# A change to a kernel

A Trainium2 kernel in raw Bass. Each change is traced through the code before it is run; then its result is given, and at the end why.

## The inputs

From the reference program:

~~~python
kernel_name = 'mk_macaron_d1_jaxref_r4_77d11f'
_drawn_inputs = setup_inputs
def setup_inputs(seed: int=0):
    np.random.seed(seed)
    _w = jnp.asarray
    def _L0_attn_setup():
        import jax, jax.numpy as jnp
        import numpy as np
        D_MODEL = 512
        N_HEAD = 16
        HEAD_DIM = D_MODEL // N_HEAD
        SCALE = 1.0 / HEAD_DIM ** 0.5
        key = jax.random.key(seed)
        kx, kq, kk, kv, ko = jax.random.split(key, 5)
        std = 1.0 / np.sqrt(D_MODEL)
        return {'x': jax.random.normal(kx, (2, 512, D_MODEL), dtype=jnp.float32), 'w_q': jax.random.normal(kq, (D_MODEL, D_MODEL), dtype=jnp.float32) * std, 'w_k': jax.random.normal(kk, (D_MODEL, D_MODEL), dtype=jnp.float32) * std, 'w_v': jax.random.normal(kv, (D_MODEL, D_MODEL), dtype=jnp.float32) * std, 'w_o': jax.random.normal(ko, (D_MODEL, D_MODEL), dtype=jnp.float32) * std}
    _L0_attn_in = _L0_attn_setup()
    def _L0_ffn_setup():
        import jax, jax.numpy as jnp
        import numpy as np
        @jax.custom_vjp
        def ste_sign(x):
            return jnp.sign(x)
        def _ste_fwd(x):
            return (jnp.sign(x), None)
        def _ste_bwd(_, g):
            return (g,)
        ste_sign.defvjp(_ste_fwd, _ste_bwd)
        D_MODEL = 512
        D_HIDDEN = 2048
        key = jax.random.key(seed)
        k_x, k_up, k_dn = jax.random.split(key, 3)
        x = jax.random.normal(k_x, (2, 512, D_MODEL), dtype=jnp.float32)
        up_weight = jax.random.normal(k_up, (D_HIDDEN, D_MODEL), dtype=jnp.float32) * 0.02
        down_weight = jax.random.normal(k_dn, (D_MODEL, D_HIDDEN), dtype=jnp.float32) * 0.02
        up_scale = jnp.ones((D_HIDDEN,), dtype=jnp.float32)
        down_scale = jnp.ones((D_MODEL,), dtype=jnp.float32)
        output_scale = jnp.ones((1,), dtype=jnp.float32)
        return {'x': x, 'up_weight': up_weight, 'down_weight': down_weight, 'up_scale': up_scale, 'down_scale': down_scale, 'output_scale': output_scale}
    _L0_ffn_in = _L0_ffn_setup()
    _d = {'L0_attn_x': _L0_attn_in['x'], 'L0_attn_w_q': _L0_attn_in['w_q'], 'L0_attn_w_k': _L0_attn_in['w_k'], 'L0_attn_w_v': _L0_attn_in['w_v'], 'L0_attn_w_o': _L0_attn_in['w_o'], 'L0_ffn_up_weight': _L0_ffn_in['up_weight'], 'L0_ffn_down_weight': _L0_ffn_in['down_weight'], 'L0_ffn_up_scale': _L0_ffn_in['up_scale'], 'L0_ffn_down_scale': _L0_ffn_in['down_scale'], 'L0_ffn_output_scale': _L0_ffn_in['output_scale']}
    _x0 = _d['L0_attn_x']
    _d['L0_attn_x'] = jax.random.normal(jax.random.fold_in(jax.random.key(seed), 1), (2, 2048, 512), dtype=_x0.dtype)
    del _x0
    return _d
def setup_inputs(seed=0):
    import zlib
    import numpy as np
    out = dict(_drawn_inputs(seed))
    spreads = {'L0_ffn_up_scale': (1.0, 0.2), 'L0_ffn_down_scale': (1.0, 0.2)}
    factors = {'L0_attn_w_q': 8.0, 'L0_attn_w_k': 8.0, 'L0_attn_w_v': 8.0, 'L0_attn_w_o': 8.0}
    for name, (base, spread) in spreads.items():
        noise = np.random.default_rng([zlib.crc32(name.encode()), seed]).standard_normal(out[name].shape)
        drawn = base * np.exp(spread * noise) if base else spread * noise
        out[name] = jnp.asarray(drawn.astype(out[name].dtype))
    for name, factor in factors.items():
        out[name] = (out[name] * factor).astype(out[name].dtype)
    return out
~~~

## The kernel

This version passes the check below. Parts that the changes do not touch are left out, as marked.

~~~python
import concourse.bass as bass
from concourse import mybir
from contextlib import ExitStack
F32 = mybir.dt.float32
F32R = mybir.dt.float32r
ALU = mybir.AluOpType
ACT = mybir.ActivationFunctionType
AX = mybir.AxisListType
P = 128
BATCH, SEQ, D, HID = 2, 2048, 512, 2048
TOK = BATCH * SEQ
HEADS, HD = 16, 32
SCALE = 1.0 / HD ** 0.5
EPS = 1e-5
CH = 512
# ... lines 16 to 18 left out
KT = SEQ // P
QC = SEQ // CH
NH = BATCH * HEADS
# ... lines 22 to 29 left out
HEAD_AT = 200
def f32(ap):
    return ap.bitcast(F32)
# ... lines 33 to 36 left out
class Chip:
# ... lines 38 to 40 left out
    def sb(self, name, at, shape, dt=F32):
        return self.nc.alloc_sbuf_tensor_at(name, shape, dt, offset=BASE + int(at * KIB))
    def sem(self, name):
        return self.ctx.enter_context(self.nc.semaphore(name))
# ... lines 45 to 48 left out
class Norm:
    def __init__(self, c, ones_mean):
        self.nc, self.ones = c.nc, ones_mean
        self.sum = c.sb("norm_sum", SUM_AT, [P, CH])
        self.sum_hi, self.sum_lo = c.sb("norm_sum_hi", SUM_HI_AT, [P, CH], F32R), c.sb("norm_sum_lo", SUM_LO_AT, [P, CH], F32R)
        self.var = c.sb("norm_var", VAR_AT, [P, CH])
        self.inverse = [c.sb(f"norm_inv{i}", at, [P, CH]) for i, at in enumerate((INV_AT, TMP_AT))]
        self.cent, self.work = c.sb("norm_cent", CENT_AT, [P, DT, CH]), c.sb("norm_work", WORK_AT, [P, DT, CH])
        self.mean_ps, self.var_ps = c.bank[0], c.bank[1]
        self.dve, self.act, self.pe = c.sem("norm_dve"), c.sem("norm_act"), c.sem("norm_pe")
        self.first, self.first_squared = c.sem("norm_first"), c.sem("norm_first_squared")
    def vector(self, dve, k, N, x, lo, hi):
        if k < 5:
            self.centre(dve, k, N, x)
        elif deferred(N):
            if k < 7:
                self.split_centred(dve, k - 5, N, lo, hi)
            elif k < 11:
# ... lines 67 to 69 left out
        elif k < 9:
            self.square_sums(dve, k - 5, N, k)
        elif k < 14:
# ... lines 73 to 75 left out
    def centre(self, dve, k, N, x):
# ... lines 77 to 81 left out
        elif k == 1:
            ins = nc.vector.tensor_tensor(self.sum[:], self.work[:, 0, :], self.work[:, 1, :], ALU.add)
        elif k == 2:
            ins = nc.vector.tensor_copy(self.sum_hi[:], self.sum[:])
        elif k == 3:
            ins = nc.vector.tensor_tensor(self.sum_lo[:], self.sum[:], f32(self.sum_hi[:]), ALU.subtract)
        else:
            dve.wait_ge(self.pe, N * 2 + 1)
            mean = self.mean_ps[:].unsqueeze(1).to_broadcast([P, DT, CH])
            ins = nc.vector.tensor_tensor(self.cent[:], x, mean, ALU.subtract)
        ins.then_inc(self.dve, 1)
    def split_centred(self, dve, i, N, lo, hi):
        h = HALF[i]
        dve.wait_ge(self.act, N * NA + 1 + i)
        self.nc.vector.tensor_tensor(lo[:, h, :], self.cent[:, h, :], f32(hi[:, h, :]), ALU.subtract).then_inc(self.dve, 1)
    def square_sums(self, dve, i, N, done):
# ... lines 98 to 105 left out
        elif i == 2:
            ins = nc.vector.tensor_copy(self.sum_hi[:], self.sum[:])
        elif i == 3:
            ins = nc.vector.tensor_tensor(self.sum_lo[:], self.sum[:], f32(self.sum_hi[:]), ALU.subtract)
        ins.then_inc(self.dve, 1)
    def invert(self, dve, i, N, done, more=0):
# ... lines 112 to 117 left out
        elif i == 1:
            dve.wait_ge(self.act, N * NA + (4 if deferred(N) else 2))
            ins = nc.vector.reciprocal(inv[:], self.sum[:])
        elif i == 2:
            ins = nc.vector.scalar_tensor_tensor(tmp[:], self.var[:], -0.5, inv[:], ALU.mult, ALU.mult)
        elif i == 3:
# ... lines 124 to 127 left out
    def scale_and_split(self, dve, i, N, lo, hi):
# ... lines 129 to 134 left out
        else:
            dve.wait_ge(self.act, N * NA + i + 1)
            ins = nc.vector.tensor_tensor(lo[:, h, :], self.work[:, h, :], f32(hi[:, h, :]), ALU.subtract)
        ins.then_inc(self.dve, 1)
    def vector_first(self, dve, st):
# ... lines 140 to 149 left out
        for h in range(2):
            nc.vector.tensor_tensor(self.cent[:, HALF[h], :], x[:, HALF[h], :], mean, ALU.subtract).then_inc(self.first, 1)
        for h in range(2):
            dve.wait_ge(self.act, 1 + h)
            ins = nc.vector.tensor_tensor(st.lo[0][:, HALF[h], :], self.cent[:, HALF[h], :], f32(st.hi[0][:, HALF[h], :]), ALU.subtract)
# ... lines 155 to 177 left out
    def scalar(self, act, k, N, hi):
# ... lines 179 to 188 left out
        elif step == 1:
# ... lines 190 to 200 left out
class Stream:
    def __init__(self, c, ones_mean):
        self.x = [c.sb(f"x{i}", at, [P, DT, CH]) for i, at in enumerate((X0_AT, X1_AT))]
        self.second = c.sb("x_second_of_attention", INV_B_AT, [P, DT, CH])
        self.out = c.sb("x_out", OUT_AT, [P, DT, CH])
        self.hi = [c.sb(f"hi{i}", at, [P, DT, CH], F32R) for i, at in enumerate((HI0_AT, HI1_AT))]
        self.lo = [c.sb(f"lo{i}", at, [P, DT, CH], F32R) for i, at in enumerate((LO0_AT, LO1_AT))]
        self.norm = Norm(c, ones_mean)
        self.loaded = [c.sem(f"x_loaded{i}") for i in range(2)]
        self.stored, self.first_half = c.sem("x_stored"), c.sem("x_first_half")
# ... lines 211 to 214 left out
    def load_first(self, sp, src):
        for h, sem in ((0, self.first_half), (1, self.loaded[0])):
            sp.dma_start(self.x[0][:, HALF[h], :], chunk(src, 0)[:, HALF[h], :]).then_inc(sem, 16)
# ... lines 218 to 225 left out
class Signs:
    def __init__(self, c, tag, up_raw, down_raw, order, stages, stage_of):
        self.order = order
        self.nc, self.up_raw, self.down_raw = c.nc, up_raw, down_raw
        self.up = c.sb(f"{tag}_up_w", BIG_AT, [P, 4, DT, CH], F32R)
        self.down = c.sb(f"{tag}_down_w", BIG_AT + 32, [P, HT, D], F32R)
        self.stages, self.stage_of = stages, stage_of
        self.loaded = [c.sem(f"{tag}_sign_loaded{i}") for i in range(len(stages))]
        self.made = [c.sem(f"{tag}_sign_made{q}") for q in range(len(order))]
        self.half, self.pool_half = c.sem(f"{tag}_sign_half"), c.sem(f"{tag}_sign_pool_half")
# ... lines 236 to 254 left out
    def vector_make(self, dve, q, count):
# ... lines 256 to 259 left out
        self.nc.vector.scalar_tensor_tensor(self.piece(q), raw, 0.0, f32(self.piece(q)), ALU.is_gt, ALU.subtract).then_inc(self.made[q], 1)
    def pool_make(self, pool, q, count):
# ... lines 262 to 266 left out
        self.nc.gpsimd.tensor_tensor(self.piece(q), raw, f32(self.piece(q)), ALU.subtract).then_inc(self.made[q], 1)
class HeadOut:
    def __init__(self, c, att, sums_scr, inv_all):
        self.nc, self.att, self.sums_scr, self.inv_all = c.nc, att, sums_scr, inv_all
        self.raw, self.total = c.sb("head_raw", HEAD_AT, [P, CH]), c.sb("head_total", HEAD_AT + 2, [P, CH])
        self.tot_t, self.inv_t = c.sb("head_tot_t", HEAD_AT + 4.75, [P, KT]), c.sb("head_inv_t", HEAD_AT + 4.8125, [P, KT])
        self.out_copied, self.sums_copied = c.sem("head_out_copied"), c.sem("head_sums_copied")
        self.out_stored, self.sums_moved = c.sem("head_out_stored"), c.sem("head_sums_moved")
        self.inv_stored, self.divided = c.sem("head_inv_stored"), c.sem("head_divided")
# ... lines 276 to 279 left out
    def copy_sums(self, act, H, t_ps):
        if H > 0:
            act.wait_ge(self.sums_moved, 32 * H)
        self.nc.scalar.activation(self.total[:], t_ps[:], ACT.Copy).then_inc(self.sums_copied, 1)
    def store_out(self, sp, H):
        row, col = H % HEADS * HD, H // HEADS * SEQ
        sp.wait_ge(self.out_copied, H + 1)
        for q in range(QC):
            sp.dma_start(self.att[row:row + HD, col + q * CH:col + (q + 1) * CH],
                         self.raw[q * HD:(q + 1) * HD, :]).then_inc(self.out_stored, 16)
    def move_sums(self, sp, H):
        sp.wait_ge(self.sums_copied, H + 1)
# ... lines 292 to 295 left out
        sp.dma_start(self.tot_t[:], self.sums_scr.rearrange("a (b c) -> (a b) c", c=KT)).then_inc(self.sums_moved, 16)
    def store_inverse(self, sp, H):
        row, col = H % HEADS, H // HEADS * SEQ
        sp.wait_ge(self.divided, H + 1)
        sp.dma_start(self.inv_all[row:row + 1, col:col + SEQ].rearrange("a (b c) -> (a b) c", c=KT),
# ... lines 301 to 308 left out
class OProj:
    def __init__(self, c, st, att, wo, inv_all):
        self.nc, self.st, self.att, self.wo, self.inv_all = c.nc, st, att, wo, inv_all
        self.raw = c.sb("op_raw", RAW_AT, [P, DT, CH])
        early = (c.sb("op_inv_first", LO0_AT, [P, DT, CH]), c.sb("op_inv_second", OUT_AT, [P, DT, CH]))
        inv_b = c.sb("op_inv_b", INV_B_AT, [P, DT, CH])
        self.inv = [early[0], early[1]] + [inv_b] * (NCH - 2)
        self.loaded, self.scaled = c.sem("op_loaded"), c.sem("op_scaled")
        self.hi_done, self.lo_done = c.sem("op_hi_done"), c.sem("op_lo_done")
        self.ready, self.added = c.sem("op_ready"), c.sem("op_added")
# ... lines 319 to 332 left out
    def pool_split_lo(self, pool, m):
        pool.wait_ge(self.hi_done, m + 1)
        self.nc.gpsimd.tensor_tensor(flat(self.st.lo[m % 2][:]), flat(self.raw[:]), flat(f32(self.st.hi[m % 2][:])),
                                     ALU.subtract).then_inc(self.lo_done, 1)
# ... lines 337 to 342 left out
    def split_lo(self, dve, m):
        dve.wait_ge(self.hi_done, m + 1)
        self.nc.vector.tensor_tensor(self.st.lo[m % 2][:], self.raw[:], f32(self.st.hi[m % 2][:]),
                                     ALU.subtract).then_inc(self.lo_done, 1)
# ... lines 347 to 363 left out
class Ffn:
    def __init__(self, c, tag, N0, st, signs, x_out, vecs, oproj=None):
        self.nc, self.N0, self.st, self.signs, self.x_out, self.vecs, self.oproj = c.nc, N0, st, signs, x_out, vecs, oproj
        self.hid_hi = c.sb(f"{tag}_hid_hi", HID_HI_AT, [P, RING, CH], F32R)
        self.hid_lo = c.sb(f"{tag}_hid_lo", HID_LO_AT, [P, RING, CH], F32R)
        self.hid = c.sb(f"{tag}_hid", HID_AT, [P, RAW, CH])
        self.up_ps = [c.bank[2], c.bank[4]]
        self.down_ps = [c.bank[5], c.bank[6], c.bank[7], c.bank[3]]
        self.up_ready, self.up_read = c.sem(f"{tag}_up_ready"), c.sem(f"{tag}_up_read")
        self.hid_ready, self.hid_used = c.sem(f"{tag}_hid_ready"), c.sem(f"{tag}_hid_used")
        self.scaled, self.out_done = c.sem(f"{tag}_scaled"), c.sem(f"{tag}_out_done")
        self.last_ready, self.last_out = c.sem(f"{tag}_last_ready"), c.sem(f"{tag}_last_out")
# ... lines 376 to 403 left out
    def vector(self, dve, n, late={}, last_step=None):
        nc, st, N, oproj = self.nc, self.st, self.N0 + n, self.oproj
        dve_at, _, _, add_at = self.steps(n)
        for ht in range(HT):
# ... lines 408 to 410 left out
            nc.vector.tensor_tensor(self.hid_lo[:, ht % RING, :], self.hid[:, ht % RAW, :],
                                    f32(self.hid_hi[:, ht % RING, :]), ALU.subtract).then_inc(self.hid_ready, 1)
# ... lines 413 to 524 left out
class Qkv:
    def __init__(self, c, st, w_st, qk_parts, v_scr):
        self.nc, self.st, self.w_st, self.qk_parts, self.v_scr, self.N0 = c.nc, st, w_st, qk_parts, v_scr, NCH
        self.w_hi, self.w_lo = c.sb("qkv_w_hi", BIG_AT, [P, 3, DT, D], F32R), c.sb("qkv_w_lo", BIG_AT + 24, [P, 3, DT, D], F32R)
        self.o_hi, self.o_lo = c.sb("qkv_o_hi", BIG_AT + 48, [P, QR, CH], F32R), c.sb("qkv_o_lo", BIG_AT + 56, [P, QR, CH], F32R)
        self.o_v = c.sb("qkv_o_v", RAW_AT, [P, QR, CH])
        self.out_ps = c.bank[4:8]
        self.w_loaded, self.w_rounded, self.w_split = c.sem("qkv_w_loaded"), c.sem("qkv_w_rounded"), c.sem("qkv_w_split")
        self.out_ready, self.act_read = c.sem("qkv_out_ready"), c.sem("qkv_act_read")
        self.qk_read, self.v_read = c.sem("qkv_qk_read"), c.sem("qkv_v_read")
        self.stored = [c.sem(f"qkv_stored{i}") for i in range(QR)]
# ... lines 536 to 549 left out
    def store(self, sp, n, t):
        s = t % QR
        if t < 8:
            sp.wait_ge(self.qk_read, 8 * n + t + 1)
            rows = slice((t % 4) * P, (t % 4 + 1) * P)
            for part, src in ((0, self.o_hi), (1, self.o_lo)):
                dst = self.qk_parts[t // 4][part][rows, n * CH:(n + 1) * CH]
                sp.dma_start(dst, f32(src[:, s, :])).then_inc(self.stored[s], 16)
        else:
            sp.wait_ge(self.v_read, 4 * n + t - 8 + 1)
            row = n * CH + (t - 8) * P
            sp.dma_start(self.v_scr[row:row + P, :], self.o_v[:, s, :]).then_inc(self.stored[s], 16)
# ... lines 562 to 564 left out
    def split_lo_weights(self, dve, i):
        w, cols = W_PARTS[i]
        dve.wait_ge(self.w_rounded, i + 1)
        self.nc.vector.tensor_tensor(self.w_lo[:, w, :, cols], self.w_st[w][:, :, cols], f32(self.w_hi[:, w, :, cols]),
                                     ALU.subtract).then_inc(self.w_split, 1)
# ... lines 570 to 573 left out
    def vector(self, dve, n, t):
        s = t % QR
        if t < 8:
            dve.wait_ge(self.act_read, n * 8 + t + 1)
            self.nc.vector.tensor_tensor(self.o_lo[:, s, :], self.out_ps[s][:], f32(self.o_hi[:, s, :]),
                                         ALU.subtract).then_inc(self.qk_read, 1)
# ... lines 580 to 593 left out
    def tensor(self, pe, n, t, between=None):
# ... lines 595 to 601 left out
        elif n > 0:
            pe.wait_ge(self.v_read, 4 * (n - 1) + t + 1)
        for dt in range(DT):
            if t == 0 and dt % 2 == 0:
                st.wait_half(pe, N, dt // 2)
            for a, b in PARTS3:
                if which < 2:
                    left, right = w[a][:, which, dt, i * P:(i + 1) * P], parts[b][:, dt, :]
                else:
                    left, right = parts[b][:, dt, i * P:(i + 1) * P], w[a][:, which, dt, :]
                ins = self.nc.tensor.matmul(self.out_ps[t % QR][:], left, right,
                                            start=(dt == 0 and (a, b) == (0, 0)),
                                            stop=(dt == DT - 1 and (a, b) == (1, 0)))
            if dt == 1 and between:
                between(pe)
        ins.then_inc(self.out_ready, 1)
        pe_at = self.steps(n)[2]
        if n < NCH - 1 and t in pe_at:
            st.norm.tensor(pe, pe_at[t], N + 1)
NB = 3
KQ, KM = 3 * HD, 3 * HD + 2
LEAD = 5
PR = 8
SR, MR = 3, 4
# ... lines 626 to 637 stand in the diff
def complete(H, u):
    return group_ends(H)[u] // QC if u >= 0 else 0
def sums_after(H):
    return SUMS_AFTER if H < NH - 1 else 2
# ... lines 642 to 649 stand in the diff
def pooled(H):
    return (0, 2, 8) if H == NH - 1 else tuple(range(0, KT, 2)) + ((KT - 1,) if H < NH - 2 else ())
def moved(H):
    return (1, 3, 4, 5, 6, 7, 10, 11) if H == NH - 1 else tuple(range(1, KT - 1, 2))
LAST_AT = {0: 0, 2: 2, 4: 4, 5: 5, 6: 6, 7: 7, 8: 3, 9: 2, 10: 4, 11: 5, 12: 2, 13: 3, 14: 6, 15: 7}
def place(H, kt):
    return LAST_AT[kt] if H == NH - 1 else kt % PR
def in_place(H, kt):
    return kt in moved(H)[:CHAINS]
def direct(H):
    return tuple(kt for kt in range(KT) if kt not in pooled(H) and kt not in moved(H))
def adds_to(H, kt):
    return sum(len(pooled(h)) - 1 for h in range(H)) + max(1, pooled(H).index(kt))
def moves_to(H, kt):
    i = moved(H).index(kt)
    return sum(len(moved(h)[i % CHAINS::CHAINS]) - 1 for h in range(H)) + i // CHAINS
def all_adds(H):
    return adds_to(H, pooled(H)[-1])
def all_moves(H, x):
    return moves_to(H, moved(H)[x::CHAINS][-1])
class Attention:
    def __init__(self, c, qk_parts, v_scr, head_out, ident, ones_sum):
        self.nc, self.qk_parts, self.v_scr, self.head_out, self.ident, self.ones_sum = c.nc, qk_parts, v_scr, head_out, ident, ones_sum
        self.q_st = [c.sb(f"att_q{i}", at, [P, SEQ], F32R) for i, at in enumerate((OUT_AT, HID_LO_AT, X0_AT))]
        self.k_st = [c.sb(f"att_k{i}", at, [P, SEQ], F32R) for i, at in enumerate((HID_HI_AT, INV_B_AT, RAW_AT))]
        self.v_st = [c.sb(f"att_v{i}", at, [P, KT, HD]) for i, at in enumerate((HID_AT + 2, HID_AT, INV_AT))]
        self.prob = [c.sb(f"att_p{i}", BIG_AT + 8 * i, [P, SEQ]) for i in range(PR)]
        self.acc = [c.sb(f"att_acc{i}", at, [P, SEQ]) for i, at in enumerate((CENT_AT, HI1_AT))]
# ... lines 678 to 690 stand in the diff
        self.move_begun, self.t_ready = c.sem("att_move_begun"), c.sem("att_t_ready")
    def tile(self, H, kt):
# ... lines 693 to 700 stand in the diff
            for i, part in enumerate(((0, 0, 1), (0, 1, 0))[which]):
                sp.dma_start(f32(st[i * HD:(i + 1) * HD, :]),
                             self.qk_parts[which][part][row:row + HD, col:col + SEQ]).then_inc(self.loaded[b], 16)
        sp.dma_start(self.v_st[b][:], self.v_scr[col:col + SEQ, row:row + HD].rearrange("(t p) d -> p t d", p=P)
# ... lines 705 to 717 stand in the diff
        pool.wait_ge(self.exp_done, UNITS * H + QC * (kt + 1))
        if i == 1:
            if H >= 2:
                pool.wait_ge(self.t_ready, H - 1)
            a = self.tile(H, pooled(H)[0])
        else:
            pool.wait_ge(self.summed, adds_to(H, kt) - 1)
            a = self.acc[H % 2]
        self.nc.gpsimd.tensor_tensor(self.acc[H % 2][:], a[:], self.tile(H, kt)[:], ALU.add).then_inc(self.summed, 1)
    def move(self, pool, H, kt):
        i = moved(H).index(kt)
        x = i % CHAINS
        pool.wait_ge(self.exp_done, UNITS * H + QC * (kt + 1))
        if i // CHAINS == 1:
            pool.wait_ge(self.p_used, KT * H + moved(H)[x] + 1)
        if moves_to(H, kt) > 1:
            pool.wait_ge(self.dma_summed[x], 16 * (moves_to(H, kt) - 1))
        pool.sem_inc(self.move_begun, 1)
        self.nc.gpsimd.dma_start(self.dma_acc[H % 2][x][:], self.tile(H, kt)[:], accum_op=ALU.add).then_inc(self.dma_summed[x], 16)
    def join_chains(self, pool, H):
        for x in range(CHAINS):
            pool.wait_ge(self.dma_summed[x], 16 * all_moves(H, x))
        if H > 0:
# ... lines 741 to 747 left out
        if H > 0:
            pool.wait_ge(self.sum_joined, 16 * H)
        pool.sem_inc(self.move_begun, 1)
        self.nc.gpsimd.dma_start(self.dma_acc[H % 2][0][:], self.acc[H % 2][:], accum_op=ALU.add).then_inc(self.sum_joined, 16)
    def pool_tile(self, pool, H, kt):
        if kt in pooled(H) and kt != pooled(H)[0]:
            self.add(pool, H, kt)
        elif kt in moved(H) and not in_place(H, kt):
            self.move(pool, H, kt)
    def last_tile_taken(self, eng, q):
        H, kt = max((h, t) for h in (NH - 2, NH - 1) for t in range(KT) if not in_place(h, t) and place(h, t) == q)
        eng.wait_ge(self.p_used, KT * H + kt + 1)
        if kt in pooled(H):
            eng.wait_ge(self.summed, adds_to(H, kt))
        elif kt in moved(H):
            eng.wait_ge(self.dma_summed[moved(H).index(kt) % CHAINS], 16 * moves_to(H, kt))
    def reduce_block(self, dve, N, m, odd, qt, q):
        dve.wait_ge(self.m_ready, N + 1)
        self.nc.vector.tensor_reduce(self.row_max[odd][:, qt, q:q + 1], m[:], axis=AX.X, op=ALU.max).then_inc(self.m_read, 1)
    def first_bank(self, n):
        return self.m_ps[n % MR] if n >= FOUR_FROM else self.m_ps[2 + n % 2]
    def first_block(self, dve, n):
        self.reduce_block(dve, n, self.first_bank(n), n // UNITS, n % UNITS // QC, n % QC)
# ... lines 771 to 785 stand in the diff
            p = QC * kt + q
            if T < NH:
# ... lines 788 to 795 stand in the diff
            self.head_out.invert(dve, H - 1)
    def tile_free(self, act, H, kt):
        if in_place(H, kt):
            if H >= 2:
                act.wait_ge(self.t_ready, H - 1)
            return
        old, h = kt, H
        while h >= 0:
            old, h = (old - 1, h) if old > 0 else (KT - 1, h - 1)
            if h >= 0 and not in_place(h, old) and place(h, old) == place(H, kt):
                break
        if h < 0:
            return
        act.wait_ge(self.p_used, KT * h + old + 1)
        if old in pooled(h):
            act.wait_ge(self.summed, adds_to(h, old))
        elif old in moved(h):
            act.wait_ge(self.dma_summed[moved(h).index(old) % CHAINS], 16 * moves_to(h, old))
    def scalar_tile(self, act, H, kt):
        self.tile_free(act, H, kt)
        into = self.tile(H, kt)
        for q in range(QC):
            if H > 0 and QC * kt + q == group_ends(H)[sums_after(H)]:
                act.wait_ge(self.t_ready, H)
                self.head_out.copy_sums(act, H - 1, self.sums_bank(H - 1))
            if H > 0 and QC * kt + q == group_ends(H)[0]:
                act.wait_ge(self.p_used, KT * H)
                self.head_out.copy_out(act, H - 1, self.o_ps)
            act.wait_ge(self.s_ready, UNITS * H + QC * kt + q + 1)
            self.nc.scalar.activation(into[:, q * CH:(q + 1) * CH], self.score_bank(H, kt, q)[:], ACT.Exp,
                                      scale=SCALE).then_inc(self.exp_done, 1)
    def score_bank(self, H, kt, q):
        return (self.s_ps + self.m_ps[2:3])[q] if H == NH - 1 else self.s_ps[(UNITS * H + kt * QC + q) % SR]
    def scores(self, pe, H, kt, q):
        i = UNITS * H + kt * QC + q
        old = i - SR
        if H == NH - 1:
            old = i - QC if kt > 0 else max(x for x in range(i - q - SR, i - q) if x % SR == q % SR)
        if old >= 0:
            pe.wait_ge(self.exp_done, old + 1)
        self.nc.tensor.matmul(self.score_bank(H, kt, q)[:], self.k_st[H % NB][0:KM, kt * P:(kt + 1) * P],
                              self.q_st[H % NB][0:KM, q * CH:(q + 1) * CH], start=True, stop=True).then_inc(self.s_ready, 1)
    def maxima(self, m, T, qt, q):
        self.nc.tensor.matmul(m[:], self.q_st[T % NB][0:KQ, qt * P:(qt + 1) * P], self.k_st[T % NB][0:KQ, q * CH:(q + 1) * CH],
                              start=True, stop=True).then_inc(self.m_ready, 1)
    def first_maxima(self, pe, n):
        T = n // UNITS
        if n % UNITS == 0:
            pe.wait_ge(self.loaded[T], PER)
        if n >= FOUR_FROM + 2:
# ... lines 846 to 857 stand in the diff
            pe.wait_ge(self.head_out.out_copied, H)
        for q in range(QC):
            rows = slice(q * HD, (q + 1) * HD)
            ins = self.nc.tensor.matmul(self.o_ps[rows, :], self.v_st[H % NB][:, kt, :], self.tile(H, kt)[:, q * CH:(q + 1) * CH],
                                        start=(kt == 0), stop=(kt == KT - 1))
        if kt in direct(H):
            if kt == direct(H)[0]:
                pe.wait_ge(self.m_read, UNITS * NH)
            for q in range(QC):
                rows = slice(q * HD, (q + 1) * HD)
                ins = self.nc.tensor.matmul(self.sums_bank(H)[rows, :], self.ones_sum[:], self.tile(H, kt)[:, q * CH:(q + 1) * CH],
                                            start=(kt == direct(H)[0]), stop=False)
        ins.then_inc(self.p_used, 1)
    def sums(self, pe, H):
        out, first = self.sums_bank(H), self.dma_acc[H % 2][0]
        if all_joined(H):
            pe.wait_ge(self.sum_joined, 16 * (H + 1))
            self.ones_product(out, first, True, True).then_inc(self.t_ready, 1)
            return
        pe.wait_ge(self.summed, all_adds(H))
        self.ones_product(out, self.acc[H % 2], not direct(H), False)
        for x in range(CHAINS):
            pe.wait_ge(self.dma_summed[x], 16 * all_moves(H, x))
            ins = self.ones_product(out, self.dma_acc[H % 2][x], False, x == CHAINS - 1)
        ins.then_inc(self.t_ready, 1)
    def ones_product(self, out, tile, start, stop):
        for q in range(QC):
            rows = slice(q * HD, (q + 1) * HD)
            ins = self.nc.tensor.matmul(out[rows, :], self.ones_sum[:], tile[:, q * CH:(q + 1) * CH], start=start, stop=stop)
        return ins
    def bank_free(self, pe, H, at):
        old = at - MR
        if old == SUMS_SLOT and H == 0:
# ... lines 891 to 905 stand in the diff
        for p in range(begin, ends[u]):
            kt, q = p // QC, p % QC
            T = H + 1 + (kt + LEAD) // KT
            if kt == KT - LEAD and q == 0 and T < NH:
                pe.wait_ge(self.loaded[T % NB], PER * (T // NB + 1))
            if T < NH:
                at = slot(p)
                self.bank_free(pe, H, at)
                self.maxima(self.m_ps[m_bank(H, at)], T, (kt + LEAD) % KT, q)
            self.scores(pe, H, kt, q)
            if beside:
                beside(p - begin)
            if H == NH - 1 and u >= ALONE_FROM and q == QC - 1:
                self.out_tile(pe, H, kt - 2)
        if u == 0 and H > 0:
            for kt in range(complete(H - 1, len(group_ends(H - 1)) - 2), KT):
                self.out_tile(pe, H - 1, kt)
# ... lines 923 to 933 stand in the diff
FIRST_FROM = {}
for _n in range(4, NCH):
    for _t in range(NT):
        FIRST_FROM[_n, _t] = sum(k for at, k in FIRST_AT.items() if at < (_n, _t))
FIRST_TURN = (NCH - 1, 7)
FOUR_FROM = FIRST_FROM[NCH - 1, 0]
def macaron_kernel(nc, xT, w_qT, w_kT, w_vT, w_oT, upT, downT, up_scale, down_scale, output_scale, outT):
    ctx = ExitStack()
    with ctx:
        def const(n, shape, dt=F32):
            return ctx.enter_context(nc.sbuf_tensor(n, shape, dt))
        def dram(n, shape, dt=F32):
            return nc.dram_tensor(n, shape, dt, kind="Internal").ap()
        x1 = dram("x_after_ffn", [P, DT, TOK])
        qk_parts = [[dram(f"{n}_{part}", [D, TOK]) for part in ("hi", "lo")] for n in ("q", "k")]
        v_scr = dram("v_rows", [TOK, D])
        att_scr = dram("attention_out", [D, TOK])
        sums_scr, inv_all = dram("prob_sums", [QC, CH]), dram("prob_inverse", [HEADS, TOK])
        ones_mean = const("ones_mean", [P, P], F32R)
        ones_sum = const("ones_sum", [P, HD])
        ident = const("ident", [P, P])
        up_s, down_s, out_s = const("up_s", [P, HT]), const("down_s", [P, DT]), const("out_s", [P, 1])
        vecs = {"up": up_s, "down": down_s}
        c = Chip(nc, ctx)
        const_loaded, const_set, scale_set = c.sem("const_loaded"), c.sem("const_set"), c.sem("scale_set")
        st = Stream(c, ones_mean)
        norm = st.norm
        w_st = [c.sb(f"qkv_raw{w}", at, [P, DT, D]) for w, at in enumerate((WO_AT, WO_AT + 8, RAW_AT))]
# ... lines 962 to 965 left out
        wo = [c.sb(f"wo_{part}", WO_AT + 8 * i, [P, DT, D], F32R) for i, part in enumerate(("hi", "lo"))]
        wo_raw = c.sb("wo_raw", HI0_AT, [P, DT, D])
        wo_loaded, wo_done = c.sem("wo_loaded"), c.sem("wo_done")
        head_out = HeadOut(c, att_scr, sums_scr, inv_all)
        att = Attention(c, qk_parts, v_scr, head_out, ident, ones_sum)
        oproj = OProj(c, st, att_scr.rearrange("(t p) n -> p t n", p=P), wo, inv_all)
        stage2 = (c.sb("sign_stage", HID_HI_AT, [P, DT, CH]), st.out, norm.cent, norm.work)
        signs2 = Signs(c, "ffn2", upT, downT, order2, stage2, {0: 0, 4: 0, 1: 1, 5: 1, 3: 1, 7: 1, 2: 2, 6: 3})
        ffn2 = Ffn(c, "ffn2", 2 * NCH, st, signs2, outT, vecs, oproj)
        LAST = NH - 1
# ... lines 976 to 978 left out
        with nc.Block() as block:
            @block.sync
            def _(sp):
# ... lines 982 to 1004 left out
                for n in range(NCH):
# ... lines 1006 to 1010 left out
                    for t in range(NT):
# ... lines 1012 to 1015 left out
                        if n == 4 and t == 2:
                            qkv.all_stored(sp, 4)
                            sp.wait_ge(att.ones_set, 2)
# ... lines 1019 to 1021 left out
                        if (n, t) == FIRST_TURN:
                            att.max_rows(sp, 0)
                qkv.all_stored(sp, NCH)
                for H in range(NH):
                    if H > 0:
                        att.head_free(sp, H)
                    if H + 2 < NH:
# ... lines 1029 to 1037 left out
                    if H > 0:
                        head_out.store_out(sp, H - 1)
                    if H > 1:
                        head_out.store_inverse(sp, H - 2)
# ... lines 1042 to 1046 left out
                    if H > 0:
                        head_out.move_sums(sp, H - 1)
                    if H == LAST:
                        head_out.store_inverse(sp, H - 1)
                signs2.load(sp, 4)
                sp.wait_ge(att.t_ready, NH)
                st.load(sp, 2 * NCH + 1, x1)
                signs2.load(sp, 5)
                head_out.store_out(sp, LAST)
# ... lines 1056 to 1058 left out
                head_out.move_sums(sp, LAST)
                oproj.load(sp, 2)
                signs2.load(sp, 3)
                head_out.store_inverse(sp, LAST)
                signs2.load(sp, 7)
                sp.wait_ge(head_out.out_stored, 16 * QC * NH)
                sp.wait_ge(head_out.inv_stored, 16 * NH)
# ... lines 1066 to 1077 left out
            def _(pool):
                nc.gpsimd.memset(f32(ones_mean[:]), 1.0 / D)
                nc.gpsimd.memset(ones_sum[:], 1.0)
                nc.gpsimd.memset(ident[:], 0.0).then_inc(const_set, 1)
                pool.wait_ge(const_set, 1)
                nc.gpsimd.affine_select(out=ident[:], in_=ident[:], compare_op=ALU.not_equal, fill=1.0,
# ... lines 1084 to 1090 left out
                pool.wait_ge(att.ones_set, NB)
                for H in range(NH):
                    for kt in range(KT):
# ... lines 1094 to 1098 left out
                        if H == 1 and kt == WO_AFTER[-1] + 1:
                            pool.wait_ge(wo_done, DT)
                            nc.gpsimd.tensor_tensor(flat(wo[1][:]), flat(wo_raw[:]), flat(f32(wo[0][:])), ALU.subtract).then_inc(wo_done, 1)
# ... lines 1102 to 1108 left out
            def _(dve):
# ... lines 1110 to 1114 left out
                    def run(e):
                        for k in steps:
                            st.vector_norm(e, k, N)
                    return run
                def first_weights(e):
                    qkv.split_lo_weights(e, 0)
                    qkv.split_lo_weights(e, 1)
                for n in range(NCH):
                    late = {0: norm.vector_first_squares, 3: norm_steps(0, 11), 4: norm_steps(0, 12), 5: norm_steps(0, 13, 14, 15)}
                    ffn1.vector(dve, n, late if n == 0 else {}, first_weights if n == NCH - 1 else None)
                for i in range(2, DT):
                    qkv.split_lo_weights(dve, i)
                for n in range(NCH):
                    if n < NCH - 1:
                        st.wait_loaded(dve, NCH + n + 1)
                        for k in qkv.DVE_AT[-1]:
                            st.vector_norm(dve, k, NCH + n + 1)
                    for t in range(NT):
                        for b in range(FIRST_AT.get((n, t), 0)):
                            att.first_block(dve, FIRST_FROM[n, t] + b)
                        qkv.vector(dve, n, t)
                        if n == 0 and t in LATE_SPLIT:
                            qkv.split_lo_weights(dve, LATE_SPLIT[t])
                        if n == 0 and t == 10:
# ... lines 1139 to 1146 stand in the diff
                        if H == LAST - 1 and kt == 15:
                            st.wait_loaded(dve, 2 * NCH)
                            oproj.add(dve, 0, 0)
                        if H == LAST and kt in (1, 3, 5):
                            oproj.add(dve, 0, (kt + 1) // 2)
                        if H == LAST and kt == 5:
                            oproj.scale(dve, 1)
                        if H == LAST and kt == 3:
                            att.last_tile_taken(dve, 0)
                            signs2.vector_make(dve, 0, 1)
                        if H == LAST and kt == 6:
                            dve.wait_ge(oproj.added, DT)
                            dve.wait_ge(att.t_ready, LAST)
                            for k in range(5):
                                st.vector_norm(dve, k, 2 * NCH)
                            norm.vector_high_and_square(dve, 2 * NCH, st.lo[0][:], st.hi[0][:])
                            for k in range(7, 12):
                                st.vector_norm(dve, k, 2 * NCH)
                def first_late(e):
                    oproj.split_lo(e, 1)
                def then_late(e):
                    head_out.invert(e, LAST)
                for n in range(NCH):
                    late = ({1: first_late, 4: norm_steps(2 * NCH, 12), 5: norm_steps(2 * NCH, 13, 14, 15), 6: then_late},
# ... lines 1171 to 1173 left out
            def _(act):
# ... lines 1175 to 1190 left out
                for H in range(NH):
                    for kt in range(KT):
# ... lines 1193 to 1203 left out
                act.wait_ge(att.p_used, KT * NH)
                head_out.copy_out(act, LAST, att.o_ps)
                signs2.wait_made(act, 4)
                def sums_late(e):
                    e.wait_ge(att.t_ready, NH)
                    head_out.copy_sums(e, LAST, att.sums_bank(LAST))
                def split_late(e):
                    oproj.split_hi(e, 1)
                def tiles_late(e):
                    for x in range(CHAINS):
                        e.wait_ge(att.dma_summed[x], 16 * all_moves(LAST, x))
                late_act = {1: (sums_late, split_late, tiles_late)}
                for n in range(NCH):
                    ffn2.scalar(act, n, MAKE2 if n == 0 else None, late_act if n == 0 else {})
            @block.tensor
            def _(pe):
                pe.wait_ge(const_set, 2)
                norm.tensor(pe, 0, 0)
                for n in range(NCH):
                    ffn1.tensor(pe, n)
                pe.wait_ge(ffn1.up_read, NCH * HT)
                for n in range(NCH):
                    for t in range(NT):
                        if n == 0 and 1 <= t <= 3:
                            pe.wait_ge(ffn1.scaled, DT * (NCH - 1) + (t if t < 3 else DT))
                        first, count = FIRST_FROM.get((n, t), 0), FIRST_AT.get((n, t), 0)
                        def between(e):
                            for b in range(count // 2):
                                att.first_maxima(e, first + b)
# ... lines 1233 to 1240 stand in the diff
                    for u, end in enumerate(group_ends(H)):
                        count = end - (group_ends(H)[u - 1] if u > 0 else 0)
                        def beside(i):
                            t = u + 1 if H == LAST else 0
# ... lines 1245 to 1251 stand in the diff
                            if (H, u, i) == (LAST, 4, 3):
                                norm.tensor(pe, 0, 2 * NCH)
                            if (H, u, i) == (LAST, 7, 3):
                                norm.tensor(pe, 1, 2 * NCH)
                        att.tensor_group(pe, H, u, beside)
                for kt in range(KT - 2, KT):
                    att.out_tile(pe, LAST, kt)
                def last_sums(e):
                    att.sums(e, LAST)
                def banks_read(e):
                    e.wait_ge(head_out.out_copied, NH)
                    e.wait_ge(head_out.sums_copied, NH)
                pe.wait_ge(att.exp_done, UNITS * NH)
                pe.wait_ge(head_out.sums_copied, LAST)
                for n in range(NCH):
                    ffn2.tensor(pe, n, *((banks_read, last_sums) if n == 0 else ()))
def kernel(L0_attn_x, L0_attn_w_q, L0_attn_w_k, L0_attn_w_v, L0_attn_w_o, L0_ffn_up_weight, L0_ffn_down_weight,
           L0_ffn_up_scale, L0_ffn_down_scale, L0_ffn_output_scale):
    import numpy as np
    from concourse import bacc
    from concourse.bass_utils import run_bass_kernel_spmd
    def tiles(a):
        a = np.asarray(a)
# ... lines 1275 to 1295 left out
~~~

## The check

Each version is built for the chip and then run in the instruction-level simulator with its race detector on. The run must end, and the outputs must be finite and agree with the reference within bounds. A version can fail by a data race, a semaphore race, a deadlock, NaN or inf, wrong values, a read of memory that it has not written, or a refusal by the build. The simulator fills memory that was never written with NaN and refuses most reads of bytes that still belong to an earlier tile.

## Change 1, to the kernel above

~~~diff
--- before.py
+++ after.py
@@ -626,12 +626,14 @@
 UNITS = KT * QC
 AHEAD = LEAD * QC
 GROUP_ENDS, LAST_ENDS = (9, 18, 27, 36, 45, 54, 64), tuple(range(8, 65, 8))
-SUMS_AFTER = TURN_AFTER = 4
-SUMS_AT = TURN_AT = GROUP_ENDS[SUMS_AFTER]
-SLOTS = UNITS + 2
+SUMS_AFTER = 4
+SUMS_AT = GROUP_ENDS[SUMS_AFTER]
+SLOTS = UNITS + 1
 CHAINS = 2
 PER = 7 * 16
-NEG = 3
+NEG = 4
+TURN = 32
+NEG_LOADS = 2 * 16 * (P // TURN)
 ALONE_FROM = 3
 def group_ends(H):
     return GROUP_ENDS if H < NH - 1 else LAST_ENDS
@@ -642,8 +644,8 @@
 def all_joined(H):
     return H < NH - 2
 def slot(p):
-    return p + (p >= SUMS_AT) + (p >= TURN_AT)
-TURN_SLOT, SUMS_SLOT = TURN_AT, SUMS_AT + 1
+    return p + (p >= SUMS_AT)
+SUMS_SLOT = SUMS_AT
 AT_SLOT = {slot(p): p for p in range(UNITS)}
 def m_bank(H, at):
     return (SLOTS * H + at) % MR
@@ -678,13 +680,13 @@
         self.dma_acc = [[c.sb(f"att_dma_acc{i}_{x}", at, [P, SEQ]) for x, at in enumerate(ats)]
                         for i, ats in enumerate(((WORK_AT, SUM_AT), (LO1_AT, X1_AT)))]
         self.row_max = [c.sb(f"att_row_max{i}", HEAD_AT + 4 + 0.25 * i, [P, KT, QC]) for i in range(2)]
-        self.neg_max = c.sb("att_neg_max", HEAD_AT + 4.5, [P, KT])
-        self.neg_hi, self.neg_lo = c.sb("att_neg_hi", HEAD_AT + 5, [KT, P], F32R), c.sb("att_neg_lo", HEAD_AT + 5.5, [KT, P], F32R)
+        self.neg_max, self.neg_t = c.sb("att_neg_max", HEAD_AT + 4.5, [P, TURN]), c.sb("att_neg_t", HEAD_AT + 4.625, [P, TURN])
+        self.neg_hi, self.neg_lo = c.sb("att_neg_hi", HEAD_AT + 5, [P, TURN], F32R), c.sb("att_neg_lo", HEAD_AT + 5.5, [P, TURN], F32R)
         self.m_ps, self.s_ps, self.o_ps = c.bank[0:4], c.bank[4:7], c.bank[7]
         self.loaded = [c.sem(f"att_loaded{i}") for i in range(NB)]
         self.ones_set = c.sem("att_ones_set")
         self.m_ready, self.m_read = c.sem("att_m_ready"), c.sem("att_m_read")
-        self.neg_dve, self.neg_pe, self.neg_loaded = c.sem("att_neg_dve"), c.sem("att_neg_pe"), c.sem("att_neg_loaded")
+        self.neg_dve, self.neg_loaded = c.sem("att_neg_dve"), c.sem("att_neg_loaded")
         self.s_ready, self.exp_done, self.p_used = c.sem("att_s_ready"), c.sem("att_exp_done"), c.sem("att_p_used")
         self.summed, self.dma_summed = c.sem("att_summed"), [c.sem(f"att_dma_summed{x}") for x in range(CHAINS)]
         self.chains_joined, self.sum_joined = c.sem("att_chains_joined"), c.sem("att_sum_joined")
@@ -693,8 +695,6 @@
         return self.dma_acc[H % 2][moved(H).index(kt)] if in_place(H, kt) else self.prob[place(H, kt)]
     def sums_bank(self, H):
         return self.m_ps[3] if H >= NH - 2 else self.m_ps[m_bank(H + 1, SUMS_SLOT)]
-    def turn_bank(self, H):
-        return self.m_ps[m_bank(H, TURN_SLOT)]
     def load(self, sp, X):
         b, row, col = X % NB, X % HEADS * HD, X // HEADS * SEQ
         for which, st in ((0, self.q_st[b]), (1, self.k_st[b])):
@@ -705,13 +705,16 @@
                      ).then_inc(self.loaded[b], 16)
     def max_rows(self, sp, H):
         for r, rows in enumerate((self.neg_hi, self.neg_lo)):
-            sp.wait_ge(self.neg_dve, NEG * H + 2 + r)
-            sp.dma_start(f32(self.q_st[H % NB][KQ + r:KQ + r + 1, :].rearrange("o (t p) -> o t p", p=P)),
-                         f32(rows[:])).then_inc(self.neg_loaded, 16)
+            sp.wait_ge(self.neg_dve, NEG * H + 3 + r)
+            row = self.q_st[H % NB][KQ + r:KQ + r + 1, :].rearrange("o (t i p) -> o i t p", i=P // TURN, p=TURN)
+            for i in range(P // TURN):
+                sp.dma_start(f32(row[:, i, :, :]), f32(rows[i * TURN:i * TURN + KT, :])).then_inc(self.neg_loaded, 16)
     def head_free(self, sp, H):
         sp.wait_ge(self.s_ready, UNITS * H)
         sp.wait_ge(self.p_used, KT * H)
     def set_ones(self, b):
+        if b == 0:
+            self.nc.gpsimd.memset(self.neg_max[:], 0.0)
         self.nc.gpsimd.memset(f32(self.k_st[b][KQ:KM, :]), 1.0).then_inc(self.ones_set, 1)
     def add(self, pool, H, kt):
         i = pooled(H).index(kt)
@@ -771,15 +774,19 @@
     def negate(self, dve, H):
         dve.wait_ge(self.m_read, UNITS * (H + 1))
         if H > 0:
-            dve.wait_ge(self.neg_pe, H)
-        self.nc.vector.tensor_reduce(self.neg_max[:], self.row_max[H % 2][:], axis=AX.X, op=ALU.max, negate=True).then_inc(self.neg_dve, 1)
-    def rows_out(self, dve, H, t_ps):
-        dve.wait_ge(self.neg_pe, H + 1)
+            dve.wait_ge(self.neg_dve, NEG * H)
+        else:
+            dve.wait_ge(self.ones_set, 1)
+        self.nc.vector.tensor_reduce(self.neg_max[:, 0:KT], self.row_max[H % 2][:], axis=AX.X, op=ALU.max, negate=True).then_inc(self.neg_dve, 1)
+    def rows_out(self, dve, H):
+        dve.wait_ge(self.neg_dve, NEG * H + 1)
+        self.nc.vector.transpose(self.neg_t[:], self.neg_max[:]).then_inc(self.neg_dve, 1)
+        dve.wait_ge(self.neg_dve, NEG * H + 2)
         if H > 0:
-            dve.wait_ge(self.neg_loaded, 32 * H)
-        self.nc.vector.tensor_copy(self.neg_hi[:], t_ps[0:KT, 0:P]).then_inc(self.neg_dve, 1)
-        dve.wait_ge(self.neg_dve, NEG * H + 2)
-        self.nc.vector.tensor_tensor(self.neg_lo[:], t_ps[0:KT, 0:P], f32(self.neg_hi[:]), ALU.subtract).then_inc(self.neg_dve, 1)
+            dve.wait_ge(self.neg_loaded, NEG_LOADS * H)
+        self.nc.vector.tensor_copy(self.neg_hi[:], self.neg_t[:]).then_inc(self.neg_dve, 1)
+        dve.wait_ge(self.neg_dve, NEG * H + 3)
+        self.nc.vector.tensor_tensor(self.neg_lo[:], self.neg_t[:], f32(self.neg_hi[:]), ALU.subtract).then_inc(self.neg_dve, 1)
     def vector_tile(self, dve, H, kt):
         T = H + 1 + (kt + LEAD) // KT
         for q in range(QC):
@@ -788,8 +795,7 @@
                 self.reduce_block(dve, UNITS * (H + 1) + AHEAD + p, self.m_ps[m_bank(H, slot(p))], T % 2, (kt + LEAD) % KT, q)
             if kt == KT - LEAD and q == 0 and H + 1 < NH:
                 self.negate(dve, H + 1)
-            if p == TURN_AT - 1 and H + 1 < NH:
-                self.rows_out(dve, H + 1, self.turn_bank(H))
+                self.rows_out(dve, H + 1)
         if H > 1 and kt == 2:
             self.head_out.invert(dve, H - 2)
         if H == NH - 1 and kt == 12:
@@ -846,12 +852,7 @@
             pe.wait_ge(self.m_read, n - 3)
         elif 2 <= n < FOUR_FROM:
             pe.wait_ge(self.m_read, n - 1)
-        if n == UNITS:
-            pe.wait_ge(self.neg_dve, NEG)
         self.maxima(self.first_bank(n), T, n % UNITS // QC, n % QC)
-    def transpose_max(self, pe, H, t_ps):
-        pe.wait_ge(self.neg_dve, NEG * H + 1)
-        self.nc.tensor.transpose(t_ps[0:KT, 0:P], self.neg_max[:], self.ident[:]).then_inc(self.neg_pe, 1)
     def out_tile(self, pe, H, kt):
         pe.wait_ge(self.exp_done, UNITS * H + QC * (kt + 1))
         if kt == 0 and H > 0:
@@ -891,15 +892,13 @@
             old -= MR
         if old == SUMS_SLOT:
             pe.wait_ge(self.head_out.sums_copied, H)
-        elif old == TURN_SLOT:
-            pe.wait_ge(self.neg_dve, NEG * (H + 2))
         elif old < 0:
             pe.wait_ge(self.m_read, UNITS * (H + 1) + AHEAD + old + 1)
         else:
             pe.wait_ge(self.m_read, min(UNITS * (H + 1) + AHEAD + AT_SLOT[old] + 1, UNITS * NH))
     def tensor_group(self, pe, H, u, beside=None):
         if u == 0:
-            pe.wait_ge(self.neg_loaded, 32 * (H + 1))
+            pe.wait_ge(self.neg_loaded, NEG_LOADS * (H + 1))
             pe.wait_ge(self.ones_set, min(H + 1, NB))
         ends = group_ends(H)
         begin = ends[u - 1] if u > 0 else 0
@@ -923,11 +922,10 @@
         if H < NH - 1 or u < ALONE_FROM:
             for kt in range(complete(H, u - 2), complete(H, u - 1)):
                 self.out_tile(pe, H, kt)
-        if u == TURN_AFTER and H + 1 < NH:
-            self.bank_free(pe, H, TURN_SLOT)
-            self.transpose_max(pe, H + 1, self.turn_bank(H))
         if u == sums_after(H) and H > 0:
             self.bank_free(pe, H, SUMS_SLOT)
+            if H == NH - 1:
+                pe.wait_ge(self.head_out.sums_copied, H - 1)
             self.sums(pe, H - 1)
 FIRST_AT = {**{(4, t): 2 for t in range(8, NT)}, **{(n, t): 2 if t in (4, 11) else 1 for n in (5, 6) for t in range(NT)},
             **{(7, t): 4 for t in range(7)}, (7, 9): 6, (7, 10): 7, (7, 11): 7}
@@ -1139,8 +1137,7 @@
                             ffn1.add_input(dve, NCH - 1)
                         if (n, t) == (FIRST_TURN[0], FIRST_TURN[1] - 1):
                             att.negate(dve, 0)
-                        if (n, t) == FIRST_TURN:
-                            att.rows_out(dve, 0, att.m_ps[2])
+                            att.rows_out(dve, 0)
                 for H in range(NH):
                     for kt in range(KT):
                         att.vector_tile(dve, H, kt)
@@ -1233,8 +1230,6 @@
                         qkv.tensor(pe, n, t, between)
                         for b in range(count // 2, count):
                             att.first_maxima(pe, first + b)
-                        if (n, t) == FIRST_TURN:
-                            att.transpose_max(pe, 0, att.m_ps[2])
                 pe.wait_ge(qkv.qk_read, 8 * NCH)
                 pe.wait_ge(qkv.v_read, 4 * NCH)
                 for H in range(NH):
@@ -1245,7 +1240,6 @@
                             first = (H, end, i) == (LAST - 1, UNITS, 0)
                             if first:
                                 pe.wait_ge(att.m_read, UNITS * NH)
-                                pe.wait_ge(att.neg_dve, NEG * NH)
                                 pe.wait_ge(wo_done, DT + 1)
                             if (H, end) == (LAST - 1, UNITS) or (H == LAST and u < 3):
                                 oproj.product(pe, 0, t, range(STEPS * i // count, STEPS * (i + 1) // count))
~~~

### Trace

1. Hunks in order.
- Constants: turn slot gone, `SLOTS` 66 to 65, `NEG` 3 to 4, `TURN = 32`, `NEG_LOADS` = 2·16·4 = 128.
- `slot`: `SUMS_SLOT` = 45, was 46; alters `m_bank`, `AT_SLOT`.
- `neg_max`, `neg_t`, `neg_hi`, `neg_lo` become [128, 32]; `neg_pe` removed.
- `turn_bank` removed.
- `max_rows`: 4 DMAs per row into `q_st` partitions 96, 97.
- `set_ones`: new GpSimd memset of `neg_max`.
- `negate`, `rows_out`: VectorE transpose in SBUF; new waits.
- `vector_tile`: `rows_out` directly after `negate`.
- `first_maxima`: wait at `n == UNITS` removed; `transpose_max` removed.
- `bank_free`: turn branch removed; `tensor_group` waits `NEG_LOADS * (H + 1)`.
- PE transpose removed; new `sums_copied` wait for H = 31.
- Main: head 0's `rows_out` moves to (7, 6); PE's `neg_dve, NEG * NH` wait removed.

2. Space, bytes from `HEAD_AT`. `row_max` 4096..4608; `neg_max` 4608..4736; `neg_t` 4736..4864; `tot_t` starts at 4.75 KiB = 4864, `inv_t` 4928..4992; `neg_hi` 5120..5248; `neg_lo` 5632..5760. The ranges do not overlap.

3. Layout. The Trainium skill, "VectorE: DVE Perf Modes", states that the VectorE transpose turns each 32×32 block on its own, SBUF to SBUF. So `neg_t[32i + t, c] = neg_max[32i + c, t]`, the maximum of query t·128 + 32i + c. The destination `"o (t i p) -> o i t p"` at index i has column t·128 + i·32 + p, source `rows[32i:32i + 16, :]`, 512 elements on both sides. The mapping matches, and rows 32i+16..32i+31, from the zero padding, are never moved. Both inputs of the subtract start at partition 0.

4. First reads. The transpose reads all 32 columns of `neg_max`; columns 16..31 come only from the memset, which carries no increment. `negate(0)` waits `ones_set >= 1`, raised by the following `k_st` memset. The Trainium skill, "GPSIMD Engine Reference", gives each core its own 16 partitions in FIFO order and completes an instruction only when all eight cores are done; it warns that consecutive Pool instructions are no barrier between cores. Here no Pool instruction reads the padding, and the reader waits for the later completion. The calls of `set_ones` are left out. A detector complaint at this point stays possible but is not shown.

5. `neg_dve` counts. Head H raises it to 4H+1 (reduce), +2 (transpose), +3 (hi), +4 (lo). `negate` waits 4H, covering the previous transpose's read and, through the chain, reads of `neg_t`. `max_rows` waits 4H+3 and 4H+4. The hi copy waits `neg_loaded >= 128H`, the full count of 8 DMAs per head; new DMAs need that copy, so no later increment fills the count. PE waits 128(H+1). No cycle: `rows_out(H+1)` needs only head H's DMAs.

6. Removed waits before the head loop. `FIRST_AT` sums: n=4 gives 8, n=5 and 6 give 14 each, so `FOUR_FROM` = 36; 28 more reach 64 at (7, 6); 20 more reach 84 = UNITS + AHEAD. `first_maxima(64)` writes bank 0 and keeps `m_read >= 61`, the read of block 60 in bank 0. Bank 2 no longer holds a transpose, so the dropped wait guarded nothing else in PSUM.

7. Bank rotation. `m_bank` = (65H + at) % 4; consecutive heads continue mod 4. H=0, at=0: bank 0, wait `m_read >= 64+20-4+1 = 81`, block 80, bank 0. Negative `old` −4..−1 maps to slots 61..64, p 60..63 of the head before: count 64H+84+64+old+1 agrees. at=49 has old=45, waiting `sums_copied >= H`. At H=0, old becomes 41, and slot 45 is unused. Middle head, H=5: `sums(4)` writes bank (325+45)%4 = 2 = `sums_bank(4)`, after the read of slot 41 (bank 366%4 = 2). Consistent.

8. Last heads. For H=30, T<32 only while kt<11, p ≤ 43. `sums(29)` writes bank (1950+45)%4 = 3; `bank_free` has old=41, waiting min(2046, 2048), bank 1991%4 = 3. `sums(30)` in head 31 also writes `m_ps[3]`; does ScalarE's copy of sums 29 finish first? `bank_free` waits only on `m_read`; the new `sums_copied >= 30` is the count after `copy_sums(29)`. Closed. Previously sums 29 went to bank (1980+46)%4 = 2.

9. Who else uses bank 3 near p = 64 of head 30? `oproj.product(pe, 0, 0, …)` starts at the last group (p=54) after `m_read`, `wo_done`; its bank lines are left out. ScalarE copies sums 29 at p == `group_ends(30)[4]` = 45, before exp of unit 45; `scores` at p ≥ 48 waits `exp_done >= i−2`, which follows that activation on ScalarE's FIFO. PE is past p=48 when the product begins, so a use of bank 3 there is ordered through a later increment.

10. Orders that went through the PE transpose. Before, `rows_out(H+1)` followed PE's group 4 of head H. Now `max_rows(H+1)` needs only DVE. It writes rows 96, 97 of `q_st[(H+1) % 3]`, last read by scores of head H−2. `negate(H+1)` waits `m_read >= 64(H+2)`, behind maxima that PE issued in head H, and matmuls complete in order. For head 0, `max_rows(sp, 0)` follows `m_read >= 64`, behind `loaded[0]`. `q_st[0]` sits at `OUT_AT`; its earlier users precede that load. `row_max[odd]` rewriting against `negate`: head H+2 uses the other parity, and head H+3's first reduce comes a full head later on VectorE, behind the wait of `rows_out(H+1)` on `neg_dve` for the reduce in `negate(H+1)`. The old `neg_pe` wait guarded PE's read of `neg_max`, which is gone.

11. The removed `neg_dve >= NEG * NH` guarded the turn bank read for head 31. With no PSUM read in `rows_out`, the banks are covered by `m_read >= 2048`. PE still waits `neg_loaded` 128·32 before head 31; that wait value, 4096, is larger than any printed DMA count (`out_stored` reaches 16·4·32 = 2048). The Trainium skill does not say what a semaphore's maximum is, so this stays a build risk, not a finding.

12. Legality. `transpose` on fp32 [128, 32], both dims multiples of 32, SBUF only. `tensor_reduce` writes a slice `[:, 0:KT]`, shape [128, 16]. The DMA destination is one partition with 16 runs of 32 elements at step 128, each element named once; the four DMAs write disjoint columns. The source takes its partitions from dim 0.

13. Weighing. Layout, counts and bank rotation all close, and the one new bank conflict (bank 3, sums 29 against sums 30) is closed by PE's waits on `exp_done`, which follow ScalarE's copy of sums 29. The riskiest new access is the transpose's read of the memset padding, closed by `dve.wait_ge(self.ones_set, 1)`. Remaining possibilities, in order: the detector flagging that memset or an order lost with the PE transpose, then a refusal over the semaphore value or the transpose. None is shown by printed lines; the forecast is a pass.

Verdict before the run: it passes the check (chance of passing: 66 in 100).

### Result

The version failed with a data race.

~~~text
RaceCondition: Serialization hazard (Pool instruction with Q7 core 6 writing SBUF partitions 96-111 then Pool instruction with Q7 core 0 writing SBUF partitions 96-111): the earlier instruction is Pool instruction #10 and engine Pool is only synchronized with Pool instructions through #9 when the current instruction issues; two Q7 cores both reading, or both writing, the same 16 SBUF partitions at the same time can corrupt data and hang the Pool engine (seen on trn2 hardware). Make the Pool engine wait for the earlier instruction's completion before it issues the current one.
Earlier instruction:
I-1551 :  PL Memset wait:S[ffn1_hid_used]>=128 out=[dt.float32@att_neg_max_110_set:[[32, 128], [1, 32]]] mode=Const constant=0 
Current instruction:
I-1552 :  PL Memset out=[dt.float32@att_k0_88_set+196608:[[2048, 2], [1, 2048]]] mode=Const constant=1065353216  update:S[att_ones_set]++1
~~~

## Trying a fix

The message names two Pool writes. I-1551, Pool instruction #10, is the new memset of `neg_max` over 128 partitions from 0, so core 6 writes 96-111. I-1552 is the memset of `k_st[0]` rows `KQ:KM`, partitions 96 and 97; its operand starts at 96, so core 0 writes there. Pool is synchronized only through #9, because the first memset carries no increment. The change's `set_ones` line set this off. Step 4 weighed reads of the padding, not two cores writing the same partitions at different addresses. The repair tried here makes Pool wait for #10 before it issues the next memset. Swapping the memsets keeps the hazard, and counting on `ones_set` would shift its other waits. An own semaphore inside `set_ones` leaves every count alone. The printed constant memsets all start at partition 0.

~~~diff
--- before.py
+++ after.py
@@ -687,5 +687,5 @@
         self.ones_set = c.sem("att_ones_set")
         self.m_ready, self.m_read = c.sem("att_m_ready"), c.sem("att_m_read")
-        self.neg_dve, self.neg_loaded = c.sem("att_neg_dve"), c.sem("att_neg_loaded")
+        self.neg_dve, self.neg_loaded, self.neg_set = c.sem("att_neg_dve"), c.sem("att_neg_loaded"), c.sem("att_neg_set")
         self.s_ready, self.exp_done, self.p_used = c.sem("att_s_ready"), c.sem("att_exp_done"), c.sem("att_p_used")
         self.summed, self.dma_summed = c.sem("att_summed"), [c.sem(f"att_dma_summed{x}") for x in range(CHAINS)]
@@ -715,5 +715,6 @@
     def set_ones(self, b):
         if b == 0:
-            self.nc.gpsimd.memset(self.neg_max[:], 0.0)
+            self.nc.gpsimd.memset(self.neg_max[:], 0.0).then_inc(self.neg_set, 1)
+            self.nc.gpsimd.wait_ge(self.neg_set, 1)
         self.nc.gpsimd.memset(f32(self.k_st[b][KQ:KM, :]), 1.0).then_inc(self.ones_set, 1)
     def add(self, pool, H, kt):
~~~

The `k_st[0]` memset now issues only after all cores finish `neg_max`, and `ones_set >= 1` then also implies that the padding is written. The wait needs only the instruction before it, so it adds no cycle. One semaphore is added where the change removed `neg_pe`. The remaining risk is a later fault that this early stop hid: the transpose, the larger `neg_loaded` counts, or bank 3 in the last heads. Those closed on recount, so a pass is likelier. Chance of passing: 77 in 100.

The patched version passed the check.

The run confirms that the wait between the two memsets closes the hazard and that no second fault lay behind it in the check; the patched version was not run on a chip. This is a cure. It gives up only the overlap of those two memsets and one semaphore, and keeps the change whole. No other printed place needs mending.

## Why change 1 failed

The rule that decides the case comes from the message: two Q7 cores must not write the same 16-partition group at once, even where the tensors share no bytes. The Trainium skill, "GPSIMD Engine Reference", agrees that consecutive Pool instructions are no barrier between cores.

Before the change, `set_ones` held only the `k_st` memset. The message says that Pool was synchronized with its own instructions through #9; the lines that do this are left out.

The message reports corruption and hangs on trn2; no chip run is shown.

The trace in hindsight. Step 4 stood at the faulty line but tested only the reader. It settled the point with "Here no Pool instruction reads the padding", having cited the warning about cores and applied it to reads alone. It took each core's 16 partitions as fixed, which is false: cores are counted from the operand's start partition. It never set the two partition ranges side by side: all 128, then `KQ:KM` = 96:98, adjacent in `set_ones` with no increment or wait between them.

Step 13 therefore ranked the wrong access as riskiest: `dve.wait_ge(self.ones_set, 1)` orders VectorE's read, not the two Pool writes. It did put the detector flagging that memset among the first of the remaining possibilities, but its forecast of a pass was false.

In step 7, the count 64H+84+64+old+1 holds only with H as the earlier head; for the waiting head it is 64H+84+old+1. The refusals that steps 11 and 13 held possible, over the wait value 4096 and the transpose, did not come: the patched version keeps both and passed the check.

To carry over. When a GpSimd compute instruction is added, compare its 16-partition groups with those of every Pool instruction before or after it that no completion wait separates from it, even if the tensors are disjoint. Count the cores from each operand's start partition. Two different cores that both write, or both read, one group are a hazard, and so is a read of bytes that another core has just written.
